# A change to a kernel

A Trainium2 kernel in raw Bass. Each change is traced through the code before it is run; then its result is given, and at the end why.

## The inputs

From the reference program:

~~~python
kernel_name = 'mk_decoder_preln_d1_seqx_r8_a9c4f9'
~~~

The reference program's inputs, by name, type and shape:

~~~text
x: float32 [32, 100, 256]
ctx_512: float32 [32, 1444, 64]
L0_attn_Wq: float32 [256, 256]
L0_attn_bq: float32 [256]
L0_attn_Wk: float32 [256, 256]
L0_attn_bk: float32 [256]
L0_attn_Wv: float32 [256, 256]
L0_attn_bv: float32 [256]
L0_attn_Wg: float32 [256, 256]
L0_attn_bg: float32 [256]
L0_attn_Wo: float32 [256, 256]
L0_attn_bo: float32 [256]
L0_attn_gn_w: float32 [256]
L0_attn_gn_b: float32 [256]
L0_attn_decay: float32 [16]
L0_xattn_Wq: float32 [2048, 256]
L0_xattn_w_kc_q: float32 [16, 128, 192]
L0_xattn_w_kc_kv: float32 [16, 128, 64]
L0_xattn_W_qr: float32 [16, 192, 64]
L0_xattn_W_kr: float32 [16, 64, 64]
L0_xattn_Wo: float32 [256, 2048]
L0_ffn_w1: float32 [704, 256]
L0_ffn_w2: float32 [704, 256]
L0_ffn_w3: float32 [256, 704]
~~~

## The kernel

This version passes the check below. Parts that the changes do not touch are left out, as marked.

~~~python
from contextlib import ExitStack
import numpy as np
import concourse.bass as bass
from concourse import mybir
F32 = mybir.dt.float32
F32R = mybir.dt.float32r
ALU = mybir.AluOpType
ACT = mybir.ActivationFunctionType
AX = mybir.AxisListType
B, S, E = 32, 100, 256
H, HD = 16, 16
L, DC = 1444, 64
K, DQ, R = 128, 192, 64
F = 704
P = 128
# ... lines 16 to 22 left out
        self.sem = ctx.enter_context(nc.semaphore(name))
# ... lines 24 to 51 left out
        for parity in (1, 0):
# ... lines 53 to 59 left out
        for parity in (1, 0):
# ... lines 61 to 64 left out
def phase_retention(nc, d, ahead):
    with ExitStack() as ctx:
        def sb(name, shape, dt=F32):
            return ctx.enter_context(nc.sbuf_tensor("a_" + name, shape, dt))
        def ps(name, shape):
            return ctx.enter_context(nc.psum_tensor("a_" + name, shape, F32))
# ... lines 71 to 123 left out
        ring = ps("ring", [P, 2, 512])
# ... lines 125 to 259 left out
        def _(act):
# ... lines 261 to 265 left out
            def copy_xnT(k):
                act.wait_ge(unit.sem, unit.at(k - 1, 10))
                for c in range(EC):
                    act.wait_ge(unit.sem, unit.at(k, c + 1))
                    act.copy(xh[:, c], ring[:, c, 0:GT]).then_inc(act_read.sem, 1)
            def copy_qk(k, w):
# ... lines 272 to 275 left out
                for c, (dst, u) in enumerate(((qT, 2), (qT, 3)) if w == 0 else ((kT, 4), (kT, 5))):
                    act.wait_ge(unit.sem, unit.at(k, u + 1))
                    act.activation(dst[:, c], ring[:, c, 0:GT], ACT.Identity,
# ... lines 279 to 284 left out
            def copy_attn(k, b):
                act.wait_ge(av_filled.sem, av_filled.at(k, b + 1))
                act.wait_ge(av_turned.sem, av_turned.at(k, b))
                act.copy(av[:], pav[:, 0:GT]).then_inc(av_copied.sem, 1)
            def copy_y(k):
                act.wait_ge(o_filled.sem, o_filled.at(k, 0))
                for c in range(EC):
                    act.wait_ge(y_turned.sem, y_turned.at(k, c + 1))
                    act.copy(yT[:, c], po[:, c, 0:GT]).then_inc(yT_copied.sem, 1)
# ... lines 294 to 321 left out
        def _(dve):
# ... lines 323 to 341 left out
            def split_low(k):
                dve.wait_ge(unit.sem, unit.at(k - 1, 10))
                for c in range(EC):
                    dve.wait_ge(act_read.sem, act_read.at(k, c + 1))
                    dve.tensor_tensor(xl[:, c], ring[:, c, 0:GT], xh[:, c].bitcast(F32),
# ... lines 347 to 351 left out
            def read_vg(k, parity, b):
                u = 6 + b
                dve.wait_ge(unit.sem, unit.at(k, u + 1))
                dve.tensor_tensor(vaug[:, parity, b, :, 0:HD],
                                  ring[0:S, u % 2, 0:E].rearrange("p (h e) -> p h e", h=H),
                                  bvg[:, 0:E].rearrange("p (h e) -> p h e", h=H),
                                  ALU.add).then_inc(dve_read.sem, 1)
                dve.tensor_tensor(z[:, parity, b], ring[0:S, u % 2, E:2 * E], bvg[:, E:2 * E],
# ... lines 360 to 482 left out
        def _(pe):
# ... lines 484 to 493 left out
            def turn_xn(k):
                for c in range(EC):
                    ring_free(k, c)
                    pe.wait_ge(xn_ready.sem, xn_ready.at(k, GB))
                    for b in range(GB):
                        mm = pe.transpose(ring[:, c, b * S:(b + 1) * S], xn[:, b, c * P:(c + 1) * P],
# ... lines 500 to 503 left out
            def project_qk(k, w):
                if w == 0:
                    pe.wait_ge(x_low.sem, x_low.at(k, EC))
                for c in range(EC):
# ... lines 508 to 510 left out
                    for n, (ww, xx, kc) in enumerate(parts):
                        mm = pe.matmul(ring[:, u % 2, 0:GT], ww[:, w, kc, c * P:(c + 1) * P], xx[:, kc],
                                       start=n == 0, stop=n == len(parts) - 1)
                    mm.then_inc(unit.sem, 1)
            def project_vg(k, b):
# ... lines 516 to 518 left out
                for n, (ww, xx, kc) in enumerate(parts):
                    mm = pe.matmul(ring[0:S, u % 2, :], xx[:, kc, b * S:(b + 1) * S], ww[:, kc],
# ... lines 521 to 599 left out
def replicate(a, rows):
    return np.ascontiguousarray(np.broadcast_to(a, (rows,) + a.shape))
# ... lines 602 to 628 left out
def phase_query_weights(nc, d, ahead, t):
    with ExitStack() as ctx:
        def sb(name, shape, dt=F32):
            return ctx.enter_context(nc.sbuf_tensor("w_" + name, shape, dt))
        def sem(name):
            return ctx.enter_context(nc.semaphore("w_" + name))
        wq, wkcq = ahead.wq, ahead.wkcq
        wqr = sb("wqr", [2 * R, HP, 3, P])
        wkr = sb("wkr", [2 * R, HP, 2 * DC])
        bank = ctx.enter_context(nc.psum_tensor("w_bank", [P, 8, 512], F32))
# ... lines 639 to 667 left out
        def _(act):
            for n in range(N_WC):
                h, c = n // EC, n % EC
                act.wait_ge(filled, n + 1)
                act.copy(t["wch"][:, c, h * DQ:(h + 1) * DQ], bank[:, n % 8, 0:DQ]).then_inc(split, 1)
        @block.vector
        def _(dve):
            for n in range(N_WC + HP):
                h, c = n // EC, n % EC
                dve.wait_ge(filled, n + 1)
                if n < N_WC:
                    dve.wait_ge(split, n + 1)
                    cols = slice(h * DQ, (h + 1) * DQ)
# ... lines 681 to 687 left out
def query_weights(ctx, nc):
    return {n: ctx.enter_context(nc.sbuf_tensor("q_" + n, shape, dt)) for n, shape, dt in (
        ("wch", [P, EC, H * DQ], F32R), ("wcl", [P, EC, H * DQ], F32R), ("ac", [P, H, 3, DC], F32),
        ("cosq", [P, 3, S], F32), ("sinq", [P, 3, S], F32))}
def phase_queries(nc, d, t, ahead):
    wch, wcl, ac, cosq, sinq = (t[n] for n in ("wch", "wcl", "ac", "cosq", "sinq"))
    with ExitStack() as ctx:
        def sb(name, shape, dt=F32):
            return ctx.enter_context(nc.sbuf_tensor("q_" + name, shape, dt))
        def ps(name, shape):
            return ctx.enter_context(nc.psum_tensor("q_" + name, shape, F32))
# ... lines 699 to 711 left out
        qs = sb("qs", [DC, 2, GB, 4, S])
# ... lines 713 to 770 left out
        def _(act):
            act.sem_inc(p_copied.sem, p_copied.credit)
            def copy_high(k, parity):
                act.wait_ge(q_filled.sem, q_filled.at(k - 2, MC))
                for c in range(EC):
                    act.wait_ge(xn_turned.sem, xn_turned.at(k, c + 1))
                    act.copy(xh[:, parity, c], pT[:, c, 0:GT]).then_inc(x_high.sem, 1)
            def slot(k, parity, more):
                for p in range(HP):
# ... lines 780 to 783 left out
                    for side in range(2):
                        cp = act.copy(qs[:, buf, :, 2 * (p % 2) + side],
                                      pp[DC * side:DC * side + DC, p % 2, 0:GT].rearrange("e (b s) -> e b s", b=GB))
# ... lines 787 to 792 left out
        def _(dve):
# ... lines 794 to 817 left out
            def table(t, c, rows):
                return t[rows, c].unsqueeze(1).broadcast_to([rows.stop - rows.start, GB, S])
            def rotate(k, p):
                full, top, bottom = slice(0, P), slice(0, DC), slice(DC, P)
# ... lines 822 to 825 left out
                for c, ops in enumerate(steps):
                    m = 3 * p + c
                    dve.wait_ge(q_filled.sem, q_filled.at(k, m + 1))
                    for rows, tab, to, place in ops:
                        mul = dve.tensor_tensor(
                            rot[to, p % 2, place].rearrange("e (b s) -> e b s", b=GB),
                            pq[rows, m % 4, 0:GT].rearrange("e (b s) -> e b s", b=GB), table(tab, c, rows), ALU.mult)
# ... lines 833 to 847 left out
        def _(pe):
# ... lines 849 to 858 left out
            def project(k, parity, m):
                pe.wait_ge(q_rotated.sem, q_rotated.at(k, m - 3))
                cols = slice(m * P, (m + 1) * P)
# ... lines 862 to 866 left out
            def absorb(k, p):
                pe.wait_ge(q_rotated.sem, q_rotated.at(k, 3 * p + 3))
                pe.wait_ge(p_copied.sem, p_copied.at(k, p - 1))
                for j in range(3):
                    for side in range(2):
                        mm = pe.matmul(pp[DC * side:DC * side + DC, p % 2, 0:GT], ac[:, 2 * p + side, j],
# ... lines 873 to 886 left out
def layout_queries(i):
    wqr = i["L0_xattn_W_qr"]
    cols = []
    for h in range(H):
        e = np.arange(P) if h % 2 == 0 else np.arange(DC, DQ)
        rest = np.arange(P, DQ) if h % 2 == 0 else np.arange(DC)
        rows = np.concatenate([e, (e + DQ // 2) % DQ, rest, (rest + DQ // 2) % DQ])
        cols.append(wqr[h][rows].T)
    wqr = np.stack(cols).reshape(2, HP, R, 3, P).transpose(0, 2, 1, 3, 4).reshape(2 * R, HP, 3, P)
    wkr = np.zeros((2, R, HP, 2, DC), np.float32)
# ... lines 897 to 903 left out
    return {
        "xWq": i["L0_xattn_Wq"], "w_kc_q": i["L0_xattn_w_kc_q"],
        "W_qrT": np.ascontiguousarray(wqr), "W_krT": wkr.reshape(2 * R, HP, 2 * DC),
# ... lines 907 to 911 left out
LREST = L - LFULL * LC
QROWS = H * S
MR = -(-QROWS // 13)
MR += MR % 2
MB = -(-QROWS // MR)
HALF = QROWS // 2
BANK = HALF // 2
PR = 4
def rows_of(c):
    return LFULL + (1 if c < LREST else 0)
def start_of(c):
    return c * LFULL + min(c, LREST)
def block_rows(r):
    return min(MR, QROWS - r * MR)
class Ring:
    def __init__(self, ctx, nc, name, units, last_units, last):
        self.index = {u: n for n, u in enumerate(units)}
        self.last_index = {u: n for n, u in enumerate(last_units)}
        self.last = last
        self.each = len(units) // 2
        assert len(units) % 2 == 0
        self.filled = [ctx.enter_context(nc.semaphore(f"{name}_filled{i}")) for i in range(2)]
        self.read = [ctx.enter_context(nc.semaphore(f"{name}_read{i}")) for i in range(2)]
    def place(self, n, unit):
        if isinstance(n, int) and n >= self.last:
            i = self.last_index[(n,) + unit]
            return i % 2, (self.last + 1) * self.each + i // 2 + 1
        i = self.index[unit]
        return i % 2, n * self.each + (self.each + i // 2 + 1)
def weights_for_cross(ctx, nc, d):
    ahead = Ahead(ctx, nc, "x")
    ahead.wkc = ahead.tensor("wkc", [K, H, DC], d["w_kc_kv"].rearrange("h k e -> k h e"))
    ahead.woT = ahead.tensor("woT", [K, H, E], d["xWoT"].rearrange("(h k) e -> k h e", k=K))
    ahead.ident = ahead.tensor("ident", [P, P], d["ident"])
    ahead.cosk = ahead.tensor("cosk", [LP, LC, DC], d["cosk"])
    ahead.sink = ahead.tensor("sink", [LP, LC, DC], d["sink"])
    return ahead
def phase_cross_attention(nc, d, ahead):
    with ExitStack() as ctx:
        def sb(name, shape, dt=F32):
            return ctx.enter_context(nc.sbuf_tensor("x_" + name, shape, dt))
        def ps(name, shape):
            return ctx.enter_context(nc.psum_tensor("x_" + name, shape, F32))
        def sig(name, each, credit=0):
            return Signal(ctx, nc, "x_" + name, each, credit)
        def transfer(name, amount, credit=0):
            return Transfer(ctx, nc, "x_" + name, credit, amount)
        ident, cosk, sink, wkc, woT = ahead.ident, ahead.cosk, ahead.sink, ahead.wkc, ahead.woT
        ones = sb("ones", [P, DC])
        wco = sb("wco", [P, H // 2, E])
        raw = sb("raw", [LP, 2, LC, DC])
        t1 = sb("t1", [LP, LC, DC])
        t2 = sb("t2", [LP, LC, DC])
        rotated = sb("rotated", [LP, LC, DC])
        kv = sb("kv", [LP, 2, LC, DC])
        ks = sb("ks", [LP, LC, 2 * DC])
        ka = sb("ka", [P, 2, L], F32R)
        kb = sb("kb", [P, 2, L], F32R)
        qraw = sb("qraw", [P, QROWS])
        qa = sb("qa", [P, 2, QROWS], F32R)
        qb = sb("qb", [P, 2, QROWS], F32R)
        mx = sb("mx", [MR, MB, 3])
        negm = sb("negm", [MR, MB])
        mrow = sb("mrow", [MB, MR], F32R)
        prob = sb("prob", [LP, PR, QROWS])
        acc = sb("acc", [LP, 2, QROWS])
        ctxs = sb("ctxs", [P, 2, BANK])
        dens = sb("dens", [P, 2, BANK])
        rden = sb("rden", [P, 2, BANK])
        ctxn = sb("ctxn", [P, 2, BANK])
        xr = sb("xr", [S, 2, E])
        x2 = sb("x2", [S, 2, E])
        psc = ps("scores", [P, 2, 2, 512])
        pav = ps("context", [P, 2, 512])
        ring = ps("ring", [P, 2, 512])
        ORDER = [("scores", j) for j in range(4)] + [("context", j) for j in range(2)]
        PIECES = len(ORDER)
        C_M = 10
        side = {(c, i): [] for c in range(LC) for i in range(PIECES)}
        for place, u in (((0, 1), ("kvT", 0)), ((0, 3), ("kvT", 1)), ((1, 1), ("kvT", 2)), ((1, 3), ("out",)),
# ... lines 992 to 999 stand in the diff
        beside = {c: [u for i in range(PIECES) for u in side[c, i]] for c in range(LC)}
        units = [u for c in range(LC) for u in beside[c]]
        ends = [("out",), ("den", 0), ("den", 1)]
        rg = Ring(ctx, nc, "x_ring", units, [(n,) + u for n in (B - 1, B, B + 1) for u in ends], B - 1)
        memset = sig("memset", 0)
        raw_zeroed = sig("raw_zeroed", 0)
        rows_set = sig("constant_rows_set", 0)
        wco_filled = sig("wco_filled", 0)
        wco_copied = sig("wco_copied", 0)
        q_loaded = transfer("q_loaded", 32)
        kv_loaded = transfer("kv_loaded", 32)
        xr_loaded = transfer("xr_loaded", 16, 16)
        m_stored = transfer("m_stored", 16)
        m_loaded = transfer("m_loaded", 16)
        x2_stored = transfer("x2_stored", 16, 32)
        rope_terms = sig("rope_terms", 3, 3)
        kv_roped = sig("kv_roped", 1, 1)
        q_high = sig("q_high", 1, 1)
        q_low = sig("q_low", 1, 1)
        kv_kept = sig("kv_kept", 1, 1)
        kv_high = sig("kv_high", 1, 1)
        kv_low = sig("kv_low", 1, 1)
        max_ready = sig("maxima_ready", 1, 1)
        rden_ready = sig("denominators_inverted", 4, 4)
        ctx_normed = sig("context_normed", 2, 2)
        s_filled = sig("scores_filled", 2 * LC)
        exp_done = sig("exp_done", 2 * LC, 2)
        av_done = sig("context_added", LC, 3)
        acc_done = sig("sums_added", LC - 1, 3)
        ctx_saved = sig("context_saved", 1)
        span = [(start_of(4 * i), start_of(4 * i + 3) + rows_of(4 * i + 3)) for i in range(3)]
        block = ctx.enter_context(nc.Block())
        N_MEMSET = 6
        def in_turn(eng, slot):
            slot(-1, 1, True)
            slot(0, 0, True)
            with eng.Fori(0, (B - 2) // 2) as i:
                for parity in (1, 0):
                    slot(i * 2 + (2 - parity), parity, True)
            slot(B - 1, 1, False)
        def is_at(n, value):
            return isinstance(n, int) and n == value
        @block.sync
        def _(sp):
            def load_kv(n, parity):
                wait(sp, kv_roped.sem, kv_roped.at(n - 3, 1))
                rows = d["ctx"][bass.ds(n, 1)].rearrange("b l e -> (b l) e")
                sp.dma_start(raw[0:LFULL, parity].rearrange("p c e -> p (c e)"),
                             rows[0:LFULL * LC].rearrange("(p c) e -> p (c e)", c=LC)).then_inc(kv_loaded.sems[parity], 16)
                sp.dma_start(raw[LFULL:LP, parity, 0:LREST].rearrange("p c e -> p (c e)"),
                             rows[LFULL * LC:L].rearrange("(p c) e -> p (c e)", c=LREST)
                             ).then_inc(kv_loaded.sems[parity], 16)
            def load_q(n, parity):
                wait(sp, q_low.sem, q_low.at(n - 2, 1))
                for rows in (slice(0, DC), slice(DC, P)):
                    sp.dma_start(qraw[rows], d["qp"][bass.ds(n, 1)].rearrange("b e n -> (b e) n")
                                 ).then_inc(q_loaded.sems[parity], 16)
            def load_xr(n, parity):
                bank, value = rg.place(n, ("out",))
                wait(sp, rg.read[bank], value)
                sp.dma_start(xr[:, parity], d["x1"][bass.ds(n, 1)].rearrange("b s e -> (b s) e")
                             ).then_inc(xr_loaded.sems[parity], 16)
            def store_x2(n, parity):
                bank, value = rg.place(n + 2, ("out",))
                sp.wait_ge(rg.read[bank], value)
                sp.dma_start(d["x2"][bass.ds(n, 1)].rearrange("b s e -> (b s) e"), x2[:, parity]
                             ).then_inc(x2_stored.sems[parity], 16)
            def load_m(n, parity):
                bank, value = rg.place(n - 1, ("mT",))
# ... lines 1069 to 1075 stand in the diff
                if ahead:
                    load_kv(n + 2, parity)
                    load_q(n + 2, parity)
                load_xr(n, parity)
                if store:
                    store_x2(n - 2, parity)
                load_m(n + 1, 1 - parity)
            for parity in range(2):
                sp.sem_inc(x2_stored.sems[parity], x2_stored.credit)
                sp.sem_inc(xr_loaded.sems[parity], xr_loaded.credit)
            load_q(0, 0)
            sp.wait_ge(raw_zeroed.sem, 1)
            load_kv(0, 0)
            load_kv(1, 1)
            load_q(1, 1)
            sp.wait_ge(memset.sem, N_MEMSET)
            sp.wait_ge(rows_set.sem, 3)
            load_m(0, 0)
            slot(0, 0, False)
            slot(1, 1, False)
            with sp.Fori(1, (B - 2) // 2) as i:
                for parity in range(2):
                    slot(i * 2 + parity, parity, True)
            slot(B - 2, 0, True, False)
            load_xr(B - 1, 1)
            store_x2(B - 3, 1)
            store_x2(B - 2, 0)
            store_x2(B - 1, 1)
            for parity in range(2):
                sp.wait_ge(x2_stored.sems[parity], x2_stored.done(B - 2 + parity, parity))
        @block.gpsimd
        def _(pool):
            pool.memset(raw[:], 0.0).then_inc(raw_zeroed.sem, 1)
            for t, v in ((ones[:], 1.0), (ctxn[:], 0.0), (acc[:], 1.0), (ctxs[:], 0.0), (xr[:], 0.0), (mx[:], 0.0)):
                pool.memset(t, v).then_inc(memset.sem, 1)
            pool.sem_inc(acc_done.sem, acc_done.credit)
# ... lines 1112 to 1120 stand in the diff
                bank, value = rg.place(n - 1, ("den", 1))
                pool.wait_ge(rg.filled[bank], value)
                for c in range(1, LC):
                    rows = rows_of(c)
                    pool.wait_ge(exp_done.sem, exp_done.at(n, 2 * c + 2))
                    first = prob[0:rows, 0] if c == 1 else acc[0:rows, parity]
                    if c > 1:
                        pool.wait_ge(acc_done.sem, acc_done.at(n, c - 1))
                    pool.tensor_tensor(acc[0:rows, parity], first, prob[0:rows, c % PR],
                                       ALU.add).then_inc(acc_done.sem, 1)
            in_turn(pool, slot)
        @block.scalar
        def _(act):
            act.sem_inc(exp_done.sem, exp_done.credit)
            def exponentials(n, c, u):
                rows = rows_of(c)
                if u == 0:
                    act.wait_ge(av_done.sem, av_done.at(n, c - 3))
                    act.wait_ge(acc_done.sem, acc_done.at(n, max(c - 4, 1) if c >= PR else c - 3))
                act.wait_ge(s_filled.sem, s_filled.at(n, 2 * c + u + 1))
                act.activation(prob[0:rows, c % PR, u * HALF:(u + 1) * HALF].rearrange("p (j s) -> p j s", j=2),
                               psc[0:rows, u, :, 0:BANK], ACT.Exp).then_inc(exp_done.sem, 1)
            def copy_turned(n, parity, i):
                if i == 0:
                    wait(act, s_filled.sem, s_filled.at(n, 0))
                bank, value = rg.place(n, ("kvT", i))
# ... lines 1147 to 1153 stand in the diff
                act.wait_ge(rg.filled[bank], value)
                act.copy(dens[:, j], ring[:, bank, 0:BANK]).then_inc(rg.read[bank], 1)
            def save_context(n):
                act.wait_ge(av_done.sem, av_done.at(n, 0))
                act.wait_ge(ctx_normed.sem, ctx_normed.at(n - 1, 2))
                act.copy(ctxs[:], pav[:, :, 0:BANK]).then_inc(ctx_saved.sem, 1)
            def slot(n, parity, more):
                if more:
                    act.wait_ge(kv_roped.sem, kv_roped.at(n, 1))
                    bank, value = rg.place(n - 1, ("kvT", 2))
                    wait(act, rg.filled[bank], value)
                    act.copy(ks[:, :, 0:DC].bitcast(F32R), rotated[:]).then_inc(kv_high.sem, 1)
                for c in range(LC):
                    if c == 1 and not is_at(n, -1) and not is_at(n, 0):
                        save_context(n)
                    for u in range(2):
                        if not is_at(n, -1):
# ... lines 1171 to 1178 stand in the diff
            in_turn(act, slot)
            save_context(B)
            for j in range(2):
                save_den(B, j)
        @block.vector
        def _(dve):
            ahead.wait(dve)
            def rope(n, parity):
                dve.wait_ge(kv_loaded.sems[parity], kv_loaded.done(n + 1, parity))
                half = DC // 2
                dve.tensor_tensor(t1[:], raw[:, parity], cosk[:], ALU.mult).then_inc(rope_terms.sem, 1)
                for to, frm in ((slice(0, half), slice(half, DC)), (slice(half, DC), slice(0, half))):
                    dve.tensor_tensor(t2[:, :, to], raw[:, parity, :, frm], sink[:, :, to],
                                      ALU.mult).then_inc(rope_terms.sem, 1)
                wait(dve, kv_kept.sem, kv_kept.at(n - 1, 1))
                dve.wait_ge(rope_terms.sem, rope_terms.at(n, 3))
                dve.tensor_tensor(rotated[:], t1[:], t2[:], ALU.add).then_inc(kv_roped.sem, 1)
            def split_kv(n):
                dve.wait_ge(kv_high.sem, kv_high.at(n, 1))
                dve.tensor_tensor(ks[:, :, DC:2 * DC].bitcast(F32R), rotated[:], ks[:, :, 0:DC],
                                  ALU.subtract).then_inc(kv_low.sem, 1)
            def split_q(n, parity):
                dve.wait_ge(q_loaded.sems[parity], q_loaded.done(n + 1, parity))
# ... lines 1202 to 1208 stand in the diff
                dve.wait_ge(rg.read[bank], value)
                cols = slice(half * (BANK // 2), (half + 1) * (BANK // 2))
                dve.reciprocal(rden[:, j, cols], dens[:, j, cols]).then_inc(rden_ready.sem, 1)
            def normalise(n, j):
                wait(dve, ctx_saved.sem, ctx_saved.at(n, 0))
                dve.wait_ge(rden_ready.sem, rden_ready.at(n, 2 * j + 2))
                bank, value = rg.place(n, ("out",))
                dve.wait_ge(rg.filled[bank], value)
                dve.tensor_tensor(ctxn[:, j], ctxs[:, j], rden[:, j], ALU.mult).then_inc(ctx_normed.sem, 1)
            def output(n, parity):
                bank, value = rg.place(n, ("out",))
                dve.wait_ge(rg.filled[bank], value)
                wait(dve, xr_loaded.sems[parity], xr_loaded.done(n - 2, parity))
                wait(dve, x2_stored.sems[parity], x2_stored.done(n - 4, parity))
                dve.tensor_tensor(x2[:, parity], ring[0:S, bank, 0:E], xr[:, parity],
                                  ALU.add).then_inc(rg.read[bank], 1)
            def maximum(n, r, i):
                bank, value = rg.place(n, ("max", r, i))
                dve.wait_ge(rg.filled[bank], value)
                a, b = span[i]
                dve.tensor_reduce(mx[0:block_rows(r), r, i:i + 1], ring[0:block_rows(r), bank, 0:b - a], AX.X,
                                  ALU.max).then_inc(rg.read[bank], 1)
            def slot(n, parity, more, ahead):
                for c in range(LC):
                    if c == 0 and more:
                        split_kv(n)
                        split_q(n, 1 - parity)
                    for u in beside[c]:
                        if u[0] == "out":
                            output(n, parity)
                        elif u[0] == "max" and more:
                            maximum(n, u[1], u[2])
                        elif u[0] == "mT" and more:
                            bank, value = rg.place(n, u)
                            dve.wait_ge(rg.filled[bank], value)
                            dve.tensor_copy(mrow[:], ring[0:MB, bank, 0:MR]).then_inc(rg.read[bank], 1)
                    if c in (5, 6, 7, 8):
                        invert(n, (c - 5) // 2, (c - 5) % 2)
                    if c in (6, 8):
                        normalise(n, (c - 6) // 2)
                    if c == C_M - 1 and more:
                        for i in (1, 2):
                            bank, value = rg.place(n, ("max", MB - 1, i))
                            dve.wait_ge(rg.read[bank], value)
                        dve.tensor_reduce(negm[:], mx[:], AX.X, ALU.max, negate=True).then_inc(max_ready.sem, 1)
                    if c == LC - 1 and ahead:
                        rope(n + 1, parity)
            for h in range(H // 2):
                dve.wait_ge(wco_filled.sem, h + 1)
                dve.tensor_copy(wco[:, h], ring[:, h % 2, 0:E]).then_inc(wco_copied.sem, 1)
            dve.wait_ge(memset.sem, N_MEMSET)
            rope(-1, 0)
            slot(-1, 1, True, True)
            slot(0, 0, True, True)
            with dve.Fori(0, (B - 4) // 2) as i:
                for parity in (1, 0):
                    slot(i * 2 + (2 - parity), parity, True, True)
            slot(B - 3, 1, True, True)
            slot(B - 2, 0, True, False)
            slot(B - 1, 1, False, False)
            output(B, 0)
            for j in range(2):
                for half in range(2):
                    invert(B, j, half)
                normalise(B, j)
            output(B + 1, 1)
        @block.tensor
        def _(pe):
            ahead.wait(pe)
            pe.sem_inc(av_done.sem, av_done.credit)
            for h in range(H // 2):
                wait(pe, wco_copied.sem, h - 1)
                for s in range(2):
                    mm = pe.matmul(ring[DC * s:DC * s + DC, h % 2, 0:E], wkc[:, h + s * (H // 2)],
                                   woT[:, h + s * (H // 2)], start=True, stop=True)
                mm.then_inc(wco_filled.sem, 1)
            pe.wait_ge(wco_copied.sem, H // 2)
            pe.wait_ge(memset.sem, N_MEMSET)
            def scores(n, parity, c, u, j):
                rows, a = rows_of(c), start_of(c)
                cols = slice(u * HALF + j * BANK, u * HALF + (j + 1) * BANK)
                out = psc[0:rows, u, j, 0:BANK]
                if j == 0:
                    pe.wait_ge(exp_done.sem, exp_done.at(n, 2 * c + u - 1))
                pe.matmul(out, ka[:, parity, a:a + rows], qa[:, parity, cols], start=True, stop=False)
                if c == 0 and u == 0 and j == 0:
                    pe.wait_ge(m_loaded.sems[parity], m_loaded.done(n, parity))
                mm = pe.matmul(out, kb[:, parity, a:a + rows], qb[:, parity, cols], start=False, stop=True)
                if j == 1:
                    mm.then_inc(s_filled.sem, 1)
            def context(n, parity, c, j):
                rows = rows_of(c)
                if j == 0:
                    pe.wait_ge(exp_done.sem, exp_done.at(n, 2 * c + 2))
                if c == 0 and j == 0:
                    wait(pe, ctx_saved.sem, ctx_saved.at(n, 0))
                for s in range(2):
                    cols = slice(s * HALF + j * BANK, s * HALF + (j + 1) * BANK)
                    mm = pe.matmul(pav[DC * s:DC * s + DC, j, 0:BANK], kv[0:rows, parity, c],
                                   prob[0:rows, c % PR, cols], start=c == 0, stop=c == LC - 1)
                if j == 1:
                    mm.then_inc(av_done.sem, 1)
            def piece(n, parity, c, i):
                kind, which = ORDER[i]
                if kind == "scores":
                    scores(n, parity, c, which // 2, which % 2)
                elif c >= 1:
                    context(n, parity, c - 1, which)
                elif not is_at(n, 0):
                    context(n - 1, 1 - parity, LC - 1, which)
            def make(n, parity, u):
                bank, value = rg.place(n, u)
                wait(pe, rg.read[bank], value - 1)
                if u[0] == "kvT":
                    pe.wait_ge(kv_low.sem, kv_low.at(n, 1))
                    a = span[u[1]][0]
                    for c in range(4 * u[1], 4 * u[1] + 4):
                        rows, b = rows_of(c), start_of(c) - a
                        mm = pe.transpose(ring[:, bank, b:b + rows], ks[0:rows, c], ident[0:rows, 0:rows])
                elif u[0] == "den":
                    wait(pe, acc_done.sem, acc_done.at(n, 0))
                    for s in range(2):
                        cols = slice(s * HALF + u[1] * BANK, s * HALF + (u[1] + 1) * BANK)
                        mm = pe.matmul(ring[DC * s:DC * s + DC, bank, 0:BANK], ones[0:LP], acc[:, 1 - parity, cols],
                                       start=True, stop=True)
                elif u[0] == "out":
                    for h in range(H // 2):
                        if h % 4 == 0:
                            wait(pe, ctx_normed.sem, ctx_normed.at(n - 1, h // 4 + 1))
                        mm = pe.matmul(ring[0:S, bank, 0:E], ctxn[:, h // 4, (h % 4) * S:(h % 4 + 1) * S],
                                       wco[:, h], start=h == 0, stop=h == H // 2 - 1)
                elif u[0] == "max":
                    if u[1] == 0 and u[2] == 0:
# ... lines 1342 to 1349 stand in the diff
                    mm = pe.transpose(ring[0:MB, bank, 0:MR], negm[:], ident[0:MR, 0:MR])
                mm.then_inc(rg.filled[bank], 1)
            def slot(n, parity, more):
                if is_at(n, 0):
                    pe.wait_ge(rows_set.sem, 3)
                for c in range(LC):
                    for i in range(PIECES):
                        if not is_at(n, -1):
                            piece(n, parity, c, i)
                        for u in side[c, i]:
                            if more or u[0] in ("den", "out"):
                                make(n, parity, u)
            in_turn(pe, slot)
            for j in range(2):
                context(B - 1, 1, LC - 1, j)
            for u in ends:
                make(B, 0, u)
            make(B + 1, 1, ("out",))
def layout_cross(i):
    sin, cos = rope_tables(L, DC)
    half = DC // 2
    sin = np.concatenate([-sin[:, :half], sin[:, half:]], 1)
    def by_row(t):
        padded = np.concatenate([t, np.zeros((LP * LC - L, DC), np.float32)])
        out = padded[:LFULL * LC].reshape(LFULL, LC, DC)
        last = np.zeros((1, LC, DC), np.float32)
        last[0, :LREST] = t[LFULL * LC:]
        return np.ascontiguousarray(np.concatenate([out, last])).astype(np.float32)
    return {"ctx": i["ctx_512"], "cosk": by_row(cos), "sink": by_row(sin), "w_kc_kv": i["L0_xattn_w_kc_kv"],
            "xWoT": np.ascontiguousarray(i["L0_xattn_Wo"].T), "ident": np.eye(P, dtype=np.float32)}
FC = 6
FM = -(-F // FC)
FW_EPS = 1e-8
def hidden_rows(m):
    return min(FM, F - m * FM)
def weights_for_ffn(ctx, nc, d):
    ahead = Ahead(ctx, nc, "f")
    ahead.ident = ahead.tensor("ident", [P, P], d["ident"])
    ahead.w1 = ahead.tensor("w1", [P, EC, F], d["w1T"].rearrange("(c p) f -> p c f", p=P))
    ahead.w2 = ahead.tensor("w2", [P, EC, F], d["w2T"].rearrange("(c p) f -> p c f", p=P))
    return ahead
def phase_ffn(nc, d, ahead):
    with ExitStack() as ctx:
        def sb(name, shape, dt=F32):
            return ctx.enter_context(nc.sbuf_tensor("f_" + name, shape, dt))
        def ps(name, shape):
            return ctx.enter_context(nc.psum_tensor("f_" + name, shape, F32))
        def sig(name, each, credit=0):
            return Signal(ctx, nc, "f_" + name, each, credit)
        ident = ahead.ident
        ones = sb("ones", [P, P])
        mhalf = sb("mhalf", [S, GB])
        w = [ahead.w1, ahead.w2, sb("w3", [P, FC, E])]
        below = sb("below", [P, 2, FC * E])
        t12 = sb("t12", [P, 2, EC, F], F32R)
        t3 = sb("t3", [P, FC, E], F32R)
        part = sb("part", [P, 3, 24])
        total = sb("total", [P, 3])
        mean = sb("mean", [P, 3])
        thr = sb("thr", [P, 3])
        nthr = sb("nthr", [P, 3])
        x = sb("x", [S, 2, GB, E])
        stats = sb("stats", [S, GB, 6])
        mv = sb("mv", [S, GB, 2])
        veps = sb("veps", [S, GB])
        rstd = sb("rstd", [S, GB])
        xn = sb("xn", [S, GB, E])
        xh = sb("xh", [P, 2, EC, GT], F32R)
        xl = sb("xl", [P, 2, EC, GT], F32R)
        th = sb("th", [FM, 2, GT])
        hid = sb("hid", [FM, 2, GT])
        hh = sb("hh", [FM, 2, FC, GT], F32R)
        hl = sb("hl", [FM, 2, FC, GT], F32R)
        y = sb("y", [S, 2, GB, E])
        pT = ps("pT", [P, EC, 512])
        ph = ps("ph", [P, 2, 2, 512])
        po = ps("po", [P, 2, 512])
        loaded = sig("weights_loaded", 0)
        constants = sig("constants_set", 0)
        w3_zeroed = sig("w3_zeroed", 0)
# ... lines 1430 to 1502 left out
        def _(act):
            act.sem_inc(h_high.sem, h_high.credit)
            def copy_high(k, parity):
                act.wait_ge(h_filled.sem, h_filled.at(k - 2, FC))
                for c in range(EC):
                    act.wait_ge(xn_turned.sem, xn_turned.at(k, c + 1))
                    act.copy(xh[:, parity, c], pT[:, c, 0:GT]).then_inc(x_high.sem, 1)
            def slot(k, parity, more):
                for m in range(FC):
# ... lines 1512 to 1519 left out
                    act.copy(hh[0:n, parity, m], hid[0:n, m % 2]).then_inc(h_high.sem, 1)
# ... lines 1521 to 1665 left out
def build(nc, d):
    for name, shape in (("x1", (B, S, E)), ("x2", (B, S, E)), ("qp", (B, DC, QROWS)), ("m", (2, MB, MR))):
# ... lines 1668 to 1698 left out
~~~

## The check

Each version is built for the chip and then run in the instruction-level simulator with its race detector on. The run must end, and the outputs must be finite and agree with the reference within bounds. A version can fail by a data race, a semaphore race, a deadlock, NaN or inf, wrong values, a read of memory that it has not written, or a refusal by the build. The simulator fills memory that was never written with NaN and refuses most reads of bytes that still belong to an earlier tile.

## Change 1, to the kernel above

~~~diff
--- before.py
+++ after.py
@@ -992,8 +992,8 @@
                          ((C_M, 2), ("mT",)), ((4, 5), ("den", 0)), ((5, 5), ("den", 1))):
             side[place].append(u)
         maxima = iter([("max", m // 3, m % 3) for m in range(3 * MB)])
-        for c, at_pieces in ((2, (0, 1, 1, 2, 3, 3)), (3, (0, 1, 1, 2, 3, 3)), (4, (0, 1, 1, 2, 3, 3)), (5, (0, 1, 2, 3)),
-                             (6, (0, 1, 2, 3)), (7, (0, 1, 2, 3)), (8, (0, 1, 2, 3)), (9, (0, 1, 1, 2, 3))):
+        for c, at_pieces in ((2, (1, 1, 3, 3, 5, 5)), (3, (1, 1, 3, 3, 5, 5)), (4, (1, 1, 3, 3)), (5, (1, 1, 3, 3)),
+                             (6, (1, 1, 3, 3)), (7, (1, 1, 3, 3)), (8, (1, 1, 3, 3, 5, 5)), (9, (1, 1, 3, 3, 5))):
             for i in at_pieces:
                 side[c, i].append(next(maxima))
         assert next(maxima, None) is None
@@ -1069,7 +1069,7 @@
                 sp.wait_ge(rg.read[bank], value)
                 sp.dma_start(d["m"][parity], mrow[:].bitcast(F32)).then_inc(m_stored.sems[parity], 16)
                 sp.wait_ge(m_stored.sems[parity], m_stored.done(n, parity))
-                sp.dma_start(qb[DC:DC + 1, parity].bitcast(F32),
+                sp.dma_start(qb[0:1, parity].bitcast(F32),
                              d["m"][parity].rearrange("r m -> (r m)")[0:QROWS].unsqueeze(0)
                              ).then_inc(m_loaded.sems[parity], 16)
             def slot(n, parity, store, ahead=True):
@@ -1112,9 +1112,9 @@
             pool.wait_ge(raw_zeroed.sem, 1)
             pool.wait_ge(memset.sem, N_MEMSET)
             for t in (kb, qb):
-                pool.memset(t[DC:P].bitcast(F32), 0.0).then_inc(rows_set.sem, 1)
+                pool.memset(t[0:DC].bitcast(F32), 0.0).then_inc(rows_set.sem, 1)
             pool.wait_ge(rows_set.sem, 2)
-            pool.memset(kb[DC:DC + 1].bitcast(F32), 1.0).then_inc(rows_set.sem, 1)
+            pool.memset(kb[0:1].bitcast(F32), 1.0).then_inc(rows_set.sem, 1)
             def slot(n, parity, more):
                 if is_at(n, -1):
                     return
@@ -1147,7 +1147,7 @@
                 act.wait_ge(rg.filled[bank], value)
                 a, b = span[i]
                 act.copy(ka[:, parity, a:b], ring[:, bank, 0:b - a])
-                act.copy(kb[0:DC, parity, a:b], ring[0:DC, bank, 0:b - a]).then_inc(rg.read[bank], 1)
+                act.copy(kb[DC:P, parity, a:b], ring[0:DC, bank, 0:b - a]).then_inc(rg.read[bank], 1)
             def save_den(n, j):
                 wait(act, ctx_normed.sem, ctx_normed.at(n - 1, j + 1))
                 bank, value = rg.place(n, ("den", j))
@@ -1171,8 +1171,8 @@
                             exponentials(n, c, u)
                         if 2 * c + u in (0, 1, 2) and more:
                             copy_turned(n, 1 - parity, 2 * c + u)
-                        if (c, u) in ((5, 0), (6, 0)):
-                            save_den(n, c - 5)
+                        if (c, u) in ((4, 1), (5, 1)):
+                            save_den(n, c - 4)
                     if c == 1 and more:
                         wait(act, av_done.sem, av_done.at(n, 0))
                         act.copy(kv[:, 1 - parity], rotated[:]).then_inc(kv_kept.sem, 1)
@@ -1202,7 +1202,7 @@
                 wait(dve, s_filled.sem, s_filled.at(n, 0))
                 dve.tensor_copy(qa[:, parity], qraw[:]).then_inc(q_high.sem, 1)
                 dve.wait_ge(q_high.sem, q_high.at(n, 1))
-                dve.tensor_tensor(qb[0:DC, parity], qraw[0:DC], qa[0:DC, parity].bitcast(F32),
+                dve.tensor_tensor(qb[DC:P, parity], qraw[DC:P], qa[DC:P, parity].bitcast(F32),
                                   ALU.subtract).then_inc(q_low.sem, 1)
             def invert(n, j, half):
                 bank, value = rg.place(n, ("den", j))
@@ -1342,8 +1342,9 @@
                         pe.wait_ge(q_low.sem, q_low.at(n, 1))
                     a, b = span[u[2]]
                     r = u[1]
+                    rows, keys = ((slice(0, DC), ka), (slice(DC, P), kb))[(3 * r + u[2]) % 2]
                     mm = pe.matmul(ring[0:block_rows(r), bank, 0:b - a],
-                                   qa[:, 1 - parity, r * MR:r * MR + block_rows(r)], ka[:, 1 - parity, a:b],
+                                   qa[rows, 1 - parity, r * MR:r * MR + block_rows(r)], keys[rows, 1 - parity, a:b],
                                    start=True, stop=True)
                 else:
                     pe.wait_ge(max_ready.sem, max_ready.at(n, 1))
~~~

### Trace

1. Hunks in order.
- `at_pieces`: moves the 39 "max" units among pieces of chunks 2 to 9. It touches the ring banks and the `rg.filled`/`rg.read` values.
- `load_m`: the maxima row goes to `qb[0:1]` instead of `qb[DC:DC+1]`.
- Pool: zeros go to rows 0:64 of `kb` and `qb`, ones to `kb[0:1]`.
- `copy_turned`: the high keys go to `kb[DC:P]`, still from `ring[0:DC]`.
- ACT `slot`: `save_den` runs after exponentials (4,1) and (5,1) instead of (5,0) and (6,0).
- `split_q`: the low part of q goes to `qb[DC:P]`.
- `make`, "max": the contraction is 64 rows, alternating `ka` rows 0:64 and `kb` rows 64:128.

2. Counts. L = 1444 with three spans of four chunks gives LC = 12, rows 121 or 120, spans 484, 480, 480. QROWS = 1600, MR = 124, MB = 13, so 39 maxima. New lists: 6+6+4+4+4+4+6+5 = 39; `assert next(maxima, None) is None` holds. With kvT 0 to 2, out, mT and two den there are 46 units, `each` = 23, even as the assert asks.

3. Unit indices now: kvT 0,1,2; out 3; m0 to m15 at 4 to 19; den0 at 20; m16 to m19 at 21 to 24; den1 at 25; m20 to m38 at 26 to 44; mT at 45. Formerly den0 was 22 and den1 27. Banks stay 0 and 1. Every party obtains its value through `rg.place`, so none keeps an old number. Does the tail agree? `last_units` order (out, den0, den1) matches chunks 1, 4, 5 of slot B-1, and its values start from `(self.last + 1) * self.each`, built from the same 23.

4. Can a semaphore value be met by the wrong increment? `rg.read` is raised by ACT and DVE. `wait(pe, rg.read[bank], value - 1)` puts each fill after the previous read of that bank, and each reader waits for its own fill. Increments in a bank are therefore a chain. At chunk 9, DVE waits for m37 (index 43) and m38 (index 44), one in each bank, before the reduce into `negm`; the chain makes these cover all earlier maxima.

5. Does the earlier `save_den` make a cycle? `save_den(n,0)` on ACT follows exponentials (4,1) and needs den0, filled by PE at (4,5). PE before that needs: scores(4,u=1), `exp_done.at(n, 8)`, which is exponentials (3,1); context(3), also 8; the reads of m12 to m15. None needs ACT beyond (4,1).
DVE reads those maxima in chunk 4, where no `invert` stands. den0 itself needs the read of index 18 (m14) and `acc_done.at(n, 0)`, the previous batch's sums.
`save_den(n,1)` after (5,1): PE reaches (5,5) with scores needing `exp_done` 9 and 10 and context(4) needing 10, all met by (4,1). It needs the read of index 23 (m18), done in DVE chunk 5. Before that DVE has only chunk 4 behind it; `invert` comes after the chunk's reads.

6. DVE onward: chunk 5 `invert(0,0)` needs ACT (4,1); chunk 7 `invert(1,0)` needs ACT (5,1). PE at (6,1) needs m18 and m19 read, both before chunk 5's invert. `normalise(n,0)` at chunk 6 needs out filled, index 3, long past. The wait in `save_den` on `ctx_normed.at(n - 1, j + 1)` concerns DVE's slot n-1, chunks 6 and 8. That is the reuse guard for `dens`, and it travels with the call.

7. Slots at the edges. In slot -1 PE has no pieces but makes all units; `acc` was set to 1.0 and PE waited for `memset`. ACT does three `copy_turned` calls, then (4,1), (5,1): same order as the fills. In slot B-1, `more` is False, maxima drop out, and den0 and den1 are still made at (4,5) and (5,5). The cycle question ends negative there too.

8. Is `kb[DC:P]` written before odd maxima read it? m1 is index 5. Index 3 waited for the read of index 1 (kvT1), and index 4 for that of index 2 (kvT2), which follows index 0 in bank 0. `rg.read` is attached to the `kb` copy, so all three spans are in place. The `ka` copy stands ahead of it on ACT, whose queue is strict FIFO; its data visibility to PE rests on the same trailing increment as in the unchanged pair of copies, with the second copy still last and attached. For even maxima no read of `ka` was added.

9. Does PE race with Pool's memset in slot -1, since `rows_set` is awaited only at slot 0? Pool now writes rows 0:64 of `kb`; the maxima read rows 64:128. Disjoint. The scores, first reading `kb` rows 0:64, start in slot 0 behind `pe.wait_ge(rows_set.sem, 3)`. Ones follow zeros through `wait_ge(rows_set.sem, 2)`.

10. Overwriting `kb[DC:P, 1-parity]` in slot n: the last maxima on it were in slot n-2, before slot n-1's scores on PE. `wait(act, s_filled.sem, s_filled.at(n, 0))` awaits those scores, and the Trainium skill's TensorE page says matmuls start and complete in program order. Slot 1 after slot -1 is covered by slot 0's scores.

11. `qb`: SP waits `rows_set` 3 before `load_m(0, 0)`, so the DMA to row 0 follows the zeroing. `split_q` writes rows 64:128, away from both. Rows 1 to 63 stay zero and meet zeros in `kb`. No byte of the 128-row score operands is left unwritten.

12. Values. Transposed `ks` gives high keys in rows 0:64 and low in 64:128. `qraw` holds q twice, so `qa` = [qh; qh]. Scores: `ka`·`qa` = kh·qh + kl·qh; `kb`·`qb` = kh·ql in the lower half plus 1·(-m) in row 0. Same sum. Maxima now use kh·qh only, for both parities alike; kl·qh is dropped. m is only a shift in the exponent, cancelled by the denominators, and it misses the true maximum by a rounding-sized amount, so exp stays near 1 at most.

13. Operand legality. `split_q`: both SBUF inputs start at 64, the same quadrant. ACT moves partitions 0:64 to 64:128; `copy` into `qs` in the query phase already shifts halves. Matmul operands both start at 64, an allowed tile row; both are F32R, N is 484 or 480, output at partition 0. The Trainium skill does not forbid float32r on half the rows.

14. Can two row tiles hit one PSUM bank at once? The PSUM page says different row tiles may not. m0 (rows 0:64) goes to bank 0, m1 (rows 64:128) to bank 1. m15 at index 19 and m16 at index 21 share bank 1 with opposite halves, but index 21 waits for DVE's read of 19. m19 (index 24) and m20 (index 26) likewise in bank 0. Each same-bank pair has a completed read between.

15. Weighing: no fault was found. The riskiest new access is the odd maxima's read of `kb[DC:P]` in slot -1, closed by the moved memset rows and the `rg.read` chain. The residual risk is an unseen builder rule for half-height float32r matmuls. The forecast is a pass.

Verdict before the run: it passes the check (chance of passing: 87 in 100).

### Result

The version passed the check.

## Why change 1 passed

A near version deadlocked:

~~~text
DeadlockException: Deadlock detected!
simulate(): machine quiescent with 54 timeline(s) still parked — deadlock:
  core 0 I-5153: parked on SemWait { wait: SyncWait { sync_type: semaphore, id: 180, ant_name: Some("x_ring_read1"), wait_mode: sem_ge_imm, wait_value: Some(46), wait_reg: None }, receive_overhead_ns: 0 }
  core 0 I-5322: parked on SemWait { wait: SyncWait { sync_type: semaphore, id: 209, ant_name: Some("x_exp_done"), wait_mode: sem_ge_imm, wait_value: Some(14), wait_reg: None }, receive_overhead_ns: 8 }
[cut]
~~~

From that version to this one:

~~~diff
--- before.py
+++ after.py
@@ -993,6 +993,6 @@
             side[place].append(u)
         maxima = iter([("max", m // 3, m % 3) for m in range(3 * MB)])
-        for c, at_pieces in ((2, (1, 1, 3, 3, 5, 5)), (3, (1, 1, 3, 3, 5, 5)), (4, (1, 1, 3, 3, 5, 5)), (5, (1, 1, 3, 3)),
-                             (6, (1, 1, 3, 3)), (7, (1, 1, 3, 3)), (8, (1, 1, 3, 3)), (9, (1, 1, 3, 3, 5))):
+        for c, at_pieces in ((2, (1, 1, 3, 3, 5, 5)), (3, (1, 1, 3, 3, 5, 5)), (4, (1, 1, 3, 3)), (5, (1, 1, 3, 3)),
+                             (6, (1, 1, 3, 3)), (7, (1, 1, 3, 3)), (8, (1, 1, 3, 3, 5, 5)), (9, (1, 1, 3, 3, 5))):
             for i in at_pieces:
                 side[c, i].append(next(maxima))
@@ -1172,6 +1172,6 @@
                         if 2 * c + u in (0, 1, 2) and more:
                             copy_turned(n, 1 - parity, 2 * c + u)
-                        if (c, u) in ((5, 0), (6, 0)):
-                            save_den(n, c - 5)
+                        if (c, u) in ((4, 1), (5, 1)):
+                            save_den(n, c - 4)
                     if c == 1 and more:
                         wait(act, av_done.sem, av_done.at(n, 0))
~~~

The fragile edge is the reuse of ring bank 0 after `("den", 0)`. That unit has index 20 at (4,5), and `wait(pe, rg.read[bank], value - 1)` holds index 22 until ACT's `save_den` reads it.

In this version index 22 is m17, attached to (5,1). `piece` runs before `make`, so `scores` for chunk 5, u=0 has already been issued. `(c, u) in ((4, 1), (5, 1))` also puts that read ahead of exponentials (5,0).

The near version listed six maxima for chunk 4, so m16 and m17 followed den0 at (4,5) as indices 21 and 22. Its `save_den(n, 0)` came after exponentials (5,0), which wait on chunk 5's scores. PE would issue those only after m17, and m17 waited for den0's read: a cycle in slot 0. Slot -1 runs no exponentials and escapes.

The message fits but names neither party; the PE and ACT lines are likely in the cut part. `x_exp_done` 14 is credit 2 plus 12, so chunk 5's exponentials never finished. `x_ring_read1` 46 is slot 0's mT (index 45), probably SP's `load_m`, downstream.

The rule comes from the code. Either differing hunk alone would break this cycle (not run). The original kernel also read at (5,0), but its next bank 0 unit was m19 at (5,1), after the scores.

On a chip. No chip run of this version is shown, and a pass in the simulator leaves that open.

The trace in hindsight. The forecast was right. Step 5 decided it: den0's fill and ACT's read need nothing beyond (4,1). It never traced the near version's edge, m17 (index 22) waiting for den0's read.

Step 5, "the reads of m12 to m15", is false: den0 needs reads only through m14 (index 18); m15 (index 19) gates index 21 in chunk 5.

Step 6, "PE at (6,1) needs m18 and m19 read", names the wrong pair of waits: m20 (index 26) needs m19's read, and m21 (index 27) needs den1's read by ACT, index 25.

Step 13 rested partly on no rule being stated; the build accepted the half-height float32r matmuls.

To carry over. When units sharing a two-bank ring are moved, recompute for each moved unit which unit two places earlier must be read, and check that its reader does not first wait on work the producer issues after the moved unit.
